# A change to a kernel

A Trainium2 kernel in raw Bass. Each change is traced through the code before it is run; then its result is given, and at the end why.

## The inputs

From the reference program:

~~~python
kernel_name = 'mk_decoder_postln_d2_seqx_r8_708a22'
~~~

The reference program's inputs, by name, type and shape:

~~~text
x: float32 [32, 128, 128]
ctx_1024: float32 [32, 128, 128]
mask_BxS2_bk0: bool [32, 128]
L0_attn_norm_w: float32 [128]
L0_attn_in_proj_w: float32 [772, 128]
L0_attn_conv_w: float32 [256, 4]
L0_attn_conv_b: float32 [256]
L0_attn_A_log: float32 [4]
L0_attn_D: float32 [4]
L0_attn_dt_bias: float32 [4]
L0_attn_out_proj_w: float32 [128, 256]
L0_xattn_Wq: float32 [128, 128]
L0_xattn_bq: float32 [128]
L0_xattn_Wk: float32 [128, 128]
L0_xattn_bk: float32 [128]
L0_xattn_Wo: float32 [128, 128]
L0_xattn_bo: float32 [128]
L0_ffn_gate_w: float32 [128, 8]
L0_ffn_w1: float32 [8, 128, 512]
L0_ffn_w2: float32 [8, 512, 128]
L1_attn_W_qkv: float32 [128, 384]
L1_attn_W_out: float32 [128, 128]
L1_attn_b_out: float32 [128]
L1_xattn_Wq: float32 [128, 128]
L1_xattn_bq: float32 [128]
L1_xattn_Wk: float32 [128, 128]
L1_xattn_bk: float32 [128]
L1_xattn_Wv: float32 [128, 128]
L1_xattn_bv: float32 [128]
L1_xattn_Wo: float32 [128, 128]
L1_xattn_bo: float32 [128]
L1_ffn_Wg: float32 [128, 6]
L1_ffn_bg: float32 [6]
L1_ffn_W1: float32 [6, 128, 256]
L1_ffn_b1: float32 [6, 256]
L1_ffn_W2: float32 [6, 256, 128]
L1_ffn_b2: float32 [6, 128]
~~~

## The kernel

This version passes the check below. Parts that the changes do not touch are left out, as marked.

~~~python
from contextlib import ExitStack
import concourse.bass as bass
from concourse import mybir
ALU = mybir.AluOpType
ACT = mybir.ActivationFunctionType
AX = mybir.AxisListType
F32 = mybir.dt.float32
BF16 = mybir.dt.bfloat16
U8 = mybir.dt.uint8
U32 = mybir.dt.uint32
P = 128
GB = 4
W = GB * P
LANES = 2
HS, PD = 4, 64
NE0, HID0, CAP = 8, 512, 32
FT0 = HID0 // P
NH, HD = 16, 8
NE1, HID1 = 6, 256
FT1 = HID1 // P
SLOTS = 6
KROWS = SLOTS * HD
SHIFT0 = 2 * KROWS
SROWS = SHIFT0 + 4
MASKED = -1e30
LN_EPS, RMS_EPS, DEN_EPS = 1e-5, 1e-6, 1e-6
TINY = 2.0 ** -26
N_CONSTANTS = 10
SEQUENCES = {
    "mamba_pe": "m_xt m_xs0 m_xs1 m_b m_c m_dtt m_gram m_dt m_z0 m_z1 m_xhr0 m_xhr1 m_out",
    "mamba_act": "m_xt_sb m_b_sb m_c_sb m_dtt_sb m_tanh0 m_tanh1 m_dt_exp m_dt_ln m_tz0 m_tz1",
    "mamba_dve": "m_stats m_moments m_sq m_ms m_norm m_tap00 m_tap01 m_tap02 m_tap03 m_tap10 m_tap11 m_tap12 m_tap13"
                 " m_xh0 m_xh1 m_gram_sb m_dt_sb m_dt_abs m_dt_one m_dt_den m_dt_rec m_dt_ratio m_dt_log1p m_dt_done"
                 " m_decay m_half m_sz0 m_sz1 m_dtx0 m_dtx1 m_skip0 m_skip1 m_gate0 m_gate1",
    "norm_dve": " ".join(f"n{n}_res n{n}_stats n{n}_mom n{n}_eps n{n}_done" for n in range(6)),
    "norm_pool": "m_rstd n0_rstd n1_rstd n2_rstd n3_rstd n4_rstd n5_rstd",
    "cross_pe": "c_kt c_xt c_q c_scores c_pt c_ot c_out",
    "cross_act": "c_kt_sb c_xt_sb c_q_sb c_exp c_ot_sb",
    "cross_dve": "c_mask c_max c_rsum c_pt_sb",
    "resid_pool": "m_twice c_resid l_resid x_resid",
    "choice_pe": "f_xt f_gt f_g f_pt f_bc f_rows f_xi f_down0 f_down1 f_add",
    "choice_act": "f_xt_sb f_gt_sb f_gexp f_xi_sb1 f_y_sb0 f_y_sb1 f_add_sb",
    "choice_dve": "f_gmax f_gsub f_gsum f_grec f_prob f_pt_sb"
                  + "".join(f" f_topv{r} f_topi{r} f_topw{r}" for r in range(CAP // 8)) + " f_idx f_idxm f_rowsel f_onehot f_rows_sb f_scat f_xi_sb0",
    "linear_pe": "l_xt l_q l_kv0 l_kv1 l_kv l_num l_at l_out",
    "linear_act": "l_xt_sb l_eq l_ek l_v l_at_sb",
    "linear_dve": "l_qmin l_qf l_kmin l_kf l_kvm l_zm l_den l_rec l_att",
    "heads_pe": "x_k x_v x_xt x_q x_nmt x_out",
    "heads_act": "x_k_sb x_k_h x_xt_sb x_q_sb x_q_h",
    "heads_dve": "x_v_sb x_k_r1 x_k_m x_k_l x_q_r1 x_q_m x_q_l x_nm_h x_nm_l x_rden x_att",
    "heads_pool": "x_zero",
    "mixture_pe": "e_xt e_gt e_g e_ct e_b2",
    "mixture_act": "e_xt_sb e_gt_sb e_exp e_ct_sb",
    "mixture_dve": "e_g_sb e_above e_equal e_tied e_rank1 e_rank e_sel e_max e_sub e_msel e_sum e_rec e_comb e_acc0",
}
COUNTED = {"m_rd": GB, "m_seg": GB, "m_yb": GB, "m_l": GB, "m_mix": GB, "f_up": NE0, "f_act": NE0,
           "x_a": 4 * GB, "x_amax": 4 * GB, "x_b": 4 * GB, "x_p": 4 * GB, "x_pv": 4 * GB,
           "e_up": NE1 * FT1, "e_act": NE1 * FT1, "e_down": NE1, "e_acc": NE1 - 1}
def decoder(nc, x, ctx_r, ctx_t, mask, w, out):
    pairs = x.shape[1] // (W * LANES)
    stack = ExitStack()
    def sb(name, shape, dt=F32):
        return stack.enter_context(nc.sbuf_tensor(name, shape, dt))
    with stack:
        sequence = {q: [stack.enter_context(nc.semaphore(f"{q}{g}")) for g in range(LANES)] for q in SEQUENCES}
        counted = {name: stack.enter_context(nc.semaphore(name)) for name in COUNTED}
        constants = stack.enter_context(nc.semaphore("constants"))
        scaled = stack.enter_context(nc.semaphore("scaled"))
        home = {step: (q, n) for q, steps in SEQUENCES.items() for n, step in enumerate(steps.split())}
        taken = {(q, g): [] for q in SEQUENCES for g in range(LANES)}
        def at(i, g, step):
            q, n = home[step]
            return sequence[q][g], i * len(SEQUENCES[q].split()) + (n + 1)
        def sig(step, g):
            q, _ = home[step]
            taken[q, g].append(step)
            assert taken[q, g] == SEQUENCES[q].split()[:len(taken[q, g])], (step, taken[q, g])
            return sequence[q][g]
        weights_in = stack.enter_context(nc.semaphore("weights_in"))
        inputs_in = [stack.enter_context(nc.semaphore(f"inputs_in{g}")) for g in range(LANES)]
        rows_moved = [stack.enter_context(nc.semaphore(f"rows_moved{g}")) for g in range(LANES)]
        parts_out = [stack.enter_context(nc.semaphore(f"parts_out{g}")) for g in range(LANES)]
        parts_in = [stack.enter_context(nc.semaphore(f"parts_in{g}")) for g in range(LANES)]
        shift_out = [stack.enter_context(nc.semaphore(f"shift_out{g}")) for g in range(LANES)]
        shift_in = [stack.enter_context(nc.semaphore(f"shift_in{g}")) for g in range(LANES)]
        stored = [stack.enter_context(nc.semaphore(f"stored{g}")) for g in range(LANES)]
        wt = {name: sb("w_" + name, list(ap.shape)) for name, ap in w.items()
              if name not in ("xbo0", "xbo1", "lbo", "xbv", "negA")}
        bcast = {name: sb("w_" + name, [P, ap.shape[0]]) for name, ap in w.items()
                 if name in ("xbo0", "xbo1", "lbo", "xbv", "negA")}
        n_weights = len(w)
        ident = sb("ident", [P, P])
        tri = sb("tri", [P, P])
        strict = sb("strict", [P, P])
        ones_row = sb("ones_row", [32, P], BF16)
        head_mask = sb("head_mask", [P, P])
        head_cols = sb("head_cols", [P, NH])
        ones_of_head = sb("ones_of_head", [P, 4, 32])
        tok_id = sb("tok_id", [P, 1])
        tok_row = sb("tok_row", [P, P])
        own_col = sb("own_col", [32, 32])
        own_quarter = sb("own_quarter", [32, 4])
        own_row = sb("own_row", [32, GB, 2])
        before = sb("before", [P, NE1, NE1])
        neg_half = sb("neg_half", [P, GB])
        a_half = sb("a_half", [P, 2])
        neg_a = sb("neg_a", [P, HS])
        wq_scaled_bias = sb("wq_scaled_bias", [P, 1])
        neg_a_exp = sb("neg_a_exp", [P, HS])
        ones4 = sb("ones4", [P, GB, 1])
        spare = sb("spare", [P, 1])
        pool_made = stack.enter_context(nc.semaphore("pool_made"))
        def lane(name, shape, dt=F32):
            return [sb(f"{name}{g}", shape, dt) for g in range(LANES)]
        def seqs(ap):
            return ap.rearrange("p (b n) -> p b n", b=GB)
        def flat(ap):
            return ap[:].rearrange("p b n -> p (b n)")
        def spread(ap, axis, count):
            v = ap.unsqueeze(axis)
            return v.broadcast_to(tuple(v.shape[:axis]) + (count,) + tuple(v.shape[axis + 1:]))
        X = lane("X", [P, GB, P])
        CR = lane("CR", [P, GB, P])
        CT = lane("CT", [P, GB, P])
        MK = lane("MK", [1, W], U8)
        MB = lane("MB", [1, W], BF16)
        R = lane("R", [P, GB, P])
        T = lane("T", [P, GB, P])
        A03 = lane("A03_", [P, 4, W])
        A47 = lane("A47_", [P, 4, W])
        A = [[seqs((A03 if n < 4 else A47)[g][:, n % 4, :]) for g in range(LANES)] for n in range(8)]
        VM = [A47[g][:].rearrange("p b (h m) -> p b h m", m=32) for g in range(LANES)]
        B16 = lane("B16", [P, W], BF16)
        HFW = lane("HF_", [P, 4, W])
        HF = [[HFW[g][:, 2 * n:2 * n + 2, :] for g in range(LANES)] for n in range(2)]
        HTW = lane("HT_", [P, 2, W])
        HT = [[HTW[g][:, n, :].rearrange("p (f n) -> p f n", f=FT0) for g in range(LANES)] for n in range(2)]
        PTW = lane("PT_", [P, 2, W])
        PT = [[PTW[g][:, n, :].rearrange("p (h n) -> p h n", h=4) for g in range(LANES)] for n in range(2)]
        PARTS = [[(HTW if n < 4 else PTW)[g][:, (n % 4) // 2, (n % 2) * (W // 2):(n % 2 + 1) * (W // 2)].bitcast(BF16)
                  for g in range(LANES)] for n in range(6)]
        g8 = [HTW[g][0:8, 0, :] for g in range(LANES)]
        cT = [HTW[g][0:NE1, 1, :] for g in range(LANES)]
        idxm = [HTW[g][0:32, 1, :].bitcast(BF16).rearrange("p (c k) -> p c k", k=CAP) for g in range(LANES)]
        HFF = [HFW[g][:].rearrange("p a n -> p (a n)") for g in range(LANES)]
        vx = [HFF[g][:, 0:GB * (P + 2)].rearrange("p (b n) -> p b n", b=GB) for g in range(LANES)]
        r144 = [HFF[g][:, 2 * W:2 * W + GB * (P + NH)].rearrange("p (b n) -> p b n", b=GB) for g in range(LANES)]
        QS = lane("QS", [SROWS, NH // 2, 2, W], BF16)
        KS = lane("KS", [SROWS, NH // 2, W], BF16)
        st6 = lane("st6", [P, GB, 6])
        mv = lane("mv", [P, GB, 2])
        sm = [lane(f"sm{n}_", [P, 64]) for n in range(8)]
        small = [lane(f"small{n}_", [32, P]) for n in range(5)]
        topv = lane("topv", [32, CAP])
        topi = lane("topi", [32, CAP], U32)
        nmp = [[HTW[g][0:NH, n, 0:W // 2].bitcast(BF16) for g in range(LANES)] for n in range(2)]
        bank = [[stack.enter_context(nc.psum_tensor(f"bank{g}{k}", [P, W], F32)) for k in range(4)]
                for g in range(LANES)]
        q_parts = [nc.dram_tensor(f"q_parts{g}", [SLOTS, P, W], BF16, kind="Internal").ap() for g in range(LANES)]
        k_parts = [nc.dram_tensor(f"k_parts{g}", [SLOTS, P, W], BF16, kind="Internal").ap() for g in range(LANES)]
        s_parts = [nc.dram_tensor(f"s_parts{g}", [2, NH, W], BF16, kind="Internal").ap() for g in range(LANES)]
        def apart(eng):
            eng.nop(nofuse=True)
        def expert_cols(g, n):
            return A47[g][:, 2:4, :].rearrange("p t (e b k) -> p (t e) b k", e=4, b=GB)[:, :, 2 * n:2 * n + 2, :]
        def bank_experts(g, n):
            return bank[g][n][:].rearrange("p (b e k) -> p e b k", b=2, k=CAP)
        def nth(i, g, step, k):
            return i * (LANES * COUNTED[step]) + (g * COUNTED[step] + k + 1)
        block = stack.enter_context(nc.Block())
        @block.sync
        def _(sp):
            for name, ap in w.items():
                dst, src = (bcast[name], ap.partition_broadcast(P)) if name in bcast else (wt[name], ap)
                sp.dma_start(dst[:], src).then_inc(weights_in, 16)
            with sp.Fori(0, pairs, 1) as i:
                def load(g):
                    sp.wait_ge(stored[g], i * 16)
                    cols = bass.ds(i * (LANES * W) + g * W, W)
                    sp.dma_start(X[g][:].rearrange("p b n -> p (b n)"), x[:, cols]).then_inc(inputs_in[g], 16)
                    sp.dma_start(CR[g][:].rearrange("p b n -> p (b n)"), ctx_r[:, cols]).then_inc(inputs_in[g], 16)
                    sp.dma_start(flat(CT[g]), ctx_t[:, cols]).then_inc(inputs_in[g], 16)
                    sp.dma_start(MK[g][:], mask[:, cols]).then_inc(inputs_in[g], 16)
                def move_expert_rows(g):
                    for half in range(2):
                        sp.wait_ge(*at(i, g, f"f_y_sb{half}"))
                        for b in range(GB):
                            for q in range(4):
                                sp.dma_start(A[4 + half][g][32 * q:32 * q + 32, b, :],
                                             A[2 + half][g][32 * b:32 * b + 32, q, :]).then_inc(rows_moved[g], 16)
                def stack_parts(g):
                    for side, names, dram in (("k", "hmhmlh", k_parts[g]), ("q", "hhmmhl", q_parts[g])):
                        sp.wait_ge(*at(i, g, f"x_{side}_l"))
                        for s, part in enumerate(names):
                            src = PARTS["hml".index(part) + (3 if side == "k" else 0)][g]
                            sp.dma_start(dram[s], src[:]).then_inc(parts_out[g], 16)
                    sp.wait_ge(parts_out[g], i * (12 * 16) + 12 * 16)
                    kd = k_parts[g].rearrange("s (d r j) n -> (s d) r j n", d=HD, j=2)
                    qd = q_parts[g].rearrange("s (d r j) n -> (s d) r j n", d=HD, j=2)
                    for j in range(2):
                        rows = slice(KROWS * j, KROWS * j + KROWS)
                        sp.dma_start(KS[g][rows], kd[:, :, j]).then_inc(parts_in[g], 16)
                        sp.dma_start(QS[g][rows, :, j], qd[:, :, j]).then_inc(parts_in[g], 16)
                def stack_shift(g):
                    sp.wait_ge(*at(i, g, "x_nm_l"))
                    for n in range(2):
                        sp.dma_start(s_parts[g][n], nmp[n][g][:]).then_inc(shift_out[g], 16)
                    sp.wait_ge(shift_out[g], i * 32 + 32)
                    sd = s_parts[g].rearrange("n (r j) m -> n r j m", j=2)
                    for j in range(2):
                        rows = slice(SHIFT0 + 2 * j, SHIFT0 + 2 * j + 2)
                        sp.dma_start(QS[g][rows, :, j], sd[:, :, j]).then_inc(shift_in[g], 16)
                def store(g):
                    sp.wait_ge(*at(i, g, "n5_done"))
                    sp.dma_start(out[:, bass.ds(i * (LANES * W) + g * W, W)],
                                 flat(X[g])).then_inc(stored[g], 16)
                for step in (load, move_expert_rows, stack_parts, stack_shift, store):
                    for g in range(LANES):
                        step(g)
            for g in range(LANES):
                sp.wait_ge(stored[g], 16 * pairs)
        @block.tensor
        def _(pe):
            pe.wait_ge(constants, N_CONSTANTS)
            pe.wait_ge(weights_in, 16 * n_weights)
            with pe.Fori(0, pairs, 1) as i:
                mm, tr = pe.matmul, pe.transpose
                def to_c(g, k, src, step):
                    for b in range(GB):
                        last = tr(bank[g][k][:, b * P:(b + 1) * P], src[:, b, :], ident[:])
                    last.then_inc(sig(step, g), 1)
                def wide(g, k, lhsT, rhs, step):
                    mm(bank[g][k][0:lhsT.shape[1], :], lhsT, rhs, start=True, stop=True).then_inc(sig(step, g), 1)
                def m_xt(g):
                    pe.wait_ge(*at(i, g, "m_norm"))
                    to_c(g, 0, R[g], "m_xt")
                def m_proj(g):
                    pe.wait_ge(*at(i, g, "m_xt_sb"))
                    t = flat(T[g])
                    wide(g, 1, wt["inT"][:, 256:384], t, "m_xs0")
                    wide(g, 2, wt["inT"][:, 384:512], t, "m_xs1")
                    wide(g, 3, wt["inT"][:, 512:640], t, "m_b")
                    wide(g, 0, wt["inT"][:, 640:768], t, "m_c")
                def m_gates(g):
                    t = flat(T[g])
                    pe.wait_ge(*at(i, g, "m_b_sb"))
                    wide(g, 3, wt["inT"][:, 768:772], t, "m_dtt")
                    pe.wait_ge(*at(i, g, "m_c_sb"))
                    for b in range(GB):
                        last = mm(bank[g][0][:, b * P:(b + 1) * P], A[0][g][:, b, :], A[1][g][:, b, :],
                                  start=True, stop=True)
                    last.then_inc(sig("m_gram", g), 1)
                    pe.wait_ge(*at(i, g, "m_dtt_sb"))
                    apart(pe)
                    for b in range(GB):
                        last = tr(bank[g][3][:, b * HS:(b + 1) * HS], g8[g][0:HS, b * P:(b + 1) * P], ident[0:HS, 0:HS])
                    last.then_inc(sig("m_dt", g), 1)
                def m_z(g):
                    t = flat(T[g])
                    pe.wait_ge(*at(i, g, "m_xh0"))
                    wide(g, 1, wt["inT"][:, 0:128], t, "m_z0")
                    pe.wait_ge(*at(i, g, "m_xh1"))
                    wide(g, 2, wt["inT"][:, 128:256], t, "m_z1")
                def m_rows(g):
                    pe.wait_ge(*at(i, g, "m_gram_sb"))
                    to_c(g, 0, A[2][g], "m_xhr0")
                    pe.wait_ge(*at(i, g, "m_dt_sb"))
                    to_c(g, 3, A[3][g], "m_xhr1")
                def m_scan(g):
                    pe.wait_ge(*at(i, g, "m_dtx1"))
                    for b in range(GB):
                        pe.wait_ge(counted["m_rd"], nth(i, g, "m_rd", b))
                        if b >= 2:
                            pe.wait_ge(counted["m_l"], nth(i, g, "m_l", b - 2))
                        mm(bank[g][b % 2][:], strict[:], PTW[g][:, b % 2, :],
                           start=True, stop=True).then_inc(counted["m_seg"], 1)
                        if b >= 1:
                            m_head_rows(g, b - 1)
                    m_head_rows(g, GB - 1)
                def m_head_rows(g, b):
                    pe.wait_ge(counted["m_mix"], nth(i, g, "m_mix", b))
                    for h in range(HS):
                        rows = slice(PD * (h % 2), PD * (h % 2) + PD)
                        last = mm(bank[g][2 + h // 2][rows, b * P:(b + 1) * P],
                                  A[4 + h // 2][g][:, b, PD * (h % 2):PD * (h % 2) + PD],
                                  HT[b % 2][g][:, h, :], start=True, stop=True)
                    last.then_inc(counted["m_yb"], 1)
                def m_out(g):
                    pe.wait_ge(*at(i, g, "m_gate1"))
                    for b in range(GB):
                        for c in range(2):
                            last = mm(bank[g][0][:, b * P:(b + 1) * P], A[6 + c][g][:, b, :],
                                      wt["outT"][:, c, :], start=(c == 0), stop=(c == 1))
                    last.then_inc(sig("m_out", g), 1)
                def c_kt(g):
                    pe.wait_ge(*at(i, g, "m_skip1"))
                    wide(g, 3, wt["wk0"][:], flat(CT[g]), "c_kt")
                def c_q(g):
                    pe.wait_ge(*at(i, g, "n0_done"))
                    to_c(g, 0, X[g], "c_xt")
                    pe.wait_ge(*at(i, g, "c_xt_sb"))
                    wide(g, 1, wt["wq0"][:], flat(T[g]), "c_q")
                def c_scores(g):
                    pe.wait_ge(*at(i, g, "c_mask"))
                    pe.wait_ge(*at(i, g, "c_q_sb"))
                    mm(bank[g][2][:], ones_row[0:1, :], MB[g][:], start=True, stop=False, skip_group_check=True)
                    for b in range(GB):
                        last = mm(bank[g][2][:, b * P:(b + 1) * P], A[1][g][:, b, :], A[0][g][:, b, :],
                                  start=False, stop=True, skip_group_check=True)
                    last.then_inc(sig("c_scores", g), 1)
                def c_pt(g):
                    pe.wait_ge(*at(i, g, "c_exp"))
                    to_c(g, 3, A[2][g], "c_pt")
                def c_ot(g):
                    pe.wait_ge(*at(i, g, "c_pt_sb"))
                    for b in range(GB):
                        last = mm(bank[g][0][:, b * P:(b + 1) * P], CR[g][:, b, :], A[3][g][:, b, :],
                                  start=True, stop=True)
                    last.then_inc(sig("c_ot", g), 1)
                def rows_times(g, k, lhs, rhs, step):
                    for b in range(GB):
                        last = mm(bank[g][k][:, b * P:(b + 1) * P], lhs[:, b, :], rhs, start=True, stop=True)
                    last.then_inc(sig(step, g), 1)
                def c_out(g):
                    pe.wait_ge(*at(i, g, "c_ot_sb"))
                    rows_times(g, 1, A[4][g], wt["wo0"][:], "c_out")
                def f_gate(g):
                    pe.wait_ge(*at(i, g, "n1_done"))
                    to_c(g, 0, X[g], "f_xt")
                    pe.wait_ge(*at(i, g, "f_xt_sb"))
                    wide(g, 1, wt["gate"][:], flat(T[g]), "f_gt")
                def f_gate_rows(g):
                    pe.wait_ge(*at(i, g, "f_gt_sb"))
                    apart(pe)
                    for b in range(GB):
                        last = tr(bank[g][2][:, b * NE0:(b + 1) * NE0], g8[g][0:NE0, b * P:(b + 1) * P],
                                  ident[0:NE0, 0:NE0])
                    last.then_inc(sig("f_g", g), 1)
                def f_prob_t(g):
                    pe.wait_ge(*at(i, g, "f_prob"))
                    tr(bank[g][3][0:32, 0:P], sm[2][g][:, 0:32], ident[:]).then_inc(sig("f_pt", g), 1)
# ... lines 342 to 351 left out
                def f_gather(g):
                    pe.wait_ge(*at(i, g, "f_onehot"))
                    for b in range(GB):
                        for n in range(2):
                            last = mm(bank[g][b // 2][:, (b % 2) * 256 + n * P:(b % 2) * 256 + n * P + P], X[g][:, b, :],
                                      A[n][g][:, :, b * CAP:(b + 1) * CAP], start=True, stop=True)
                    last.then_inc(sig("f_xi", g), 1)
# ... lines 359 to 371 left out
                def f_down(g, e):
                    pe.wait_ge(counted["f_act"], nth(i, g, "f_act", e))
                    for f in range(FT0):
                        last = mm(bank[g][2 + e // 4][:, (e % 4) * P:(e % 4 + 1) * P], HT[e % 2][g][:, f, :],
                                  wt["w2"][:, e, f, :], start=(f == 0), stop=(f == FT0 - 1))
                    if e % 4 == 3:
                        last.then_inc(sig(f"f_down{e // 4}", g), 1)
                def f_add(g):
                    pe.wait_ge(*at(i, g, "f_scat"))
                    pe.wait_ge(rows_moved[g], i * (32 * 16) + 32 * 16)
                    for b in range(GB):
                        for h in range(2):
                            last = mm(bank[g][0][:, b * P:(b + 1) * P], HFW[g][:, h, b * P:(b + 1) * P], A[4 + h][g][:, b, :],
                                      start=(h == 0), stop=(h == 1))
                    last.then_inc(sig("f_add", g), 1)
                def l_q(g):
                    pe.wait_ge(*at(i, g, "n2_done"))
                    to_c(g, 0, X[g], "l_xt")
                    pe.wait_ge(*at(i, g, "l_xt_sb"))
                    wide(g, 1, wt["lqkv"][:, 0:P], flat(T[g]), "l_q")
                    for b in range(GB):
                        last = mm(bank[g][2 + b // 2][:, (b % 2) * 256:(b % 2) * 256 + 256], T[g][:, b, :],
# ... lines 394 to 396 left out
                def l_kv(g):
                    pe.wait_ge(*at(i, g, "l_kf"))
                    pe.wait_ge(*at(i, g, "l_v"))
                    for b in range(GB):
                        last = mm(bank[g][2 + b // 2][:, (b % 2) * 256:(b % 2) * 256 + P + 1], A[1][g][:, b, :],
                                  vx[g][:, b, 0:P + 1], start=True, stop=True)
                    last.then_inc(sig("l_kv", g), 1)
                def l_num(g):
                    pe.wait_ge(*at(i, g, "l_zm"))
                    for b in range(GB):
                        last = mm(bank[g][b // 2][:, (b % 2) * 256:(b % 2) * 256 + P + NH], A[0][g][:, b, :],
                                  r144[g][:, b, :], start=True, stop=True)
                    last.then_inc(sig("l_num", g), 1)
                def l_at(g):
                    pe.wait_ge(*at(i, g, "l_att"))
                    to_c(g, 2, A[2][g], "l_at")
                def l_out(g):
                    pe.wait_ge(*at(i, g, "l_at_sb"))
                    rows_times(g, 3, A[3][g], wt["lout"][:], "l_out")
                def x_k(g):
                    pe.wait_ge(*at(i, g, "l_att"))
                    wide(g, 0, wt["wk1"][:], flat(CT[g]), "x_k")
                    rows_times(g, 1, CT[g], wt["wv1"][:], "x_v")
                def x_q(g):
                    pe.wait_ge(*at(i, g, "n3_done"))
                    to_c(g, 2, X[g], "x_xt")
                    pe.wait_ge(*at(i, g, "x_xt_sb"))
                    wide(g, 3, wt["wq1"][:], flat(T[g]), "x_q")
                def x_max(g):
                    pe.wait_ge(parts_in[g], i * (4 * 16) + 4 * 16)
# ... lines 427 to 438 left out
                def x_nmt(g):
                    pe.wait_ge(counted["x_amax"], nth(i, g, "x_amax", 4 * GB - 1))
                    for b in range(GB):
                        last = tr(bank[g][0][0:NH, b * P:(b + 1) * P], sm[0][g][:, b * NH:(b + 1) * NH], ident[:])
                    last.then_inc(sig("x_nmt", g), 1)
# ... lines 444 to 469 left out
                def x_out(g):
                    pe.wait_ge(*at(i, g, "x_att"))
                    rows_times(g, 0, A[3][g], wt["wo1"][:], "x_out")
                def e_gate(g):
                    pe.wait_ge(*at(i, g, "n4_done"))
                    to_c(g, 0, X[g], "e_xt")
                    pe.wait_ge(*at(i, g, "e_xt_sb"))
                    wide(g, 1, wt["wg"][:], flat(T[g]), "e_gt")
                def e_gate_rows(g):
                    pe.wait_ge(*at(i, g, "e_gt_sb"))
                    apart(pe)
                    for b in range(GB):
                        last = tr(bank[g][2][:, b * NE1:(b + 1) * NE1], g8[g][0:NE1, b * P:(b + 1) * P],
                                  ident[0:NE1, 0:NE1])
                    last.then_inc(sig("e_g", g), 1)
                def e_bias(g):
                    pe.wait_ge(*at(i, g, "e_comb"))
                    for b in range(GB):
                        last = tr(bank[g][2][0:NE1, b * P:(b + 1) * P], sm[6][g][:, b * NE1:(b + 1) * NE1], ident[:])
                    last.then_inc(sig("e_ct", g), 1)
                    pe.wait_ge(*at(i, g, "e_ct_sb"))
                    rows_times(g, 3, seqs(cT[g]), wt["b2"][:], "e_b2")
                def e_experts(g):
                    pe.wait_ge(*at(i, g, "e_acc0"))
                    for e in range(NE1 + 1):
                        if e < NE1:
                            for f in range(FT1):
# ... lines 497 to 499 left out
                                mm(bank[g][n % 2][:], wt["we1"][:, e, f * P:(f + 1) * P],
                                   flat(T[g]), start=True, stop=True).then_inc(counted["e_up"], 1)
                        if e >= 1:
                            e_down(g, e - 1)
# ... lines 504 to 519 left out
        def _(dve):
            def const(ins):
                ins.then_inc(constants, 1)
            const(dve.memset(ones_row[:], 1.0))
            const(dve.memset(neg_half[:], -0.5))
# ... lines 525 to 531 left out
            const(dve.tensor_scalar(neg_a[:], neg_a_exp[:], -1.0, None, ALU.mult))
            dve.wait_ge(constants, N_CONSTANTS)
            with dve.Fori(0, pairs, 1) as i:
                def rsum(out_, in_, op=ALU.add, negate=False):
                    return dve.tensor_reduce(out_, in_, AX.X, op, negate=negate)
# ... lines 537 to 545 left out
                def norm_stats(n):
                    def step(g):
                        dve.wait_ge(*at(i, g, f"n{n}_res"))
                        stats_steps(g, R[g], f"n{n}").then_inc(sig(f"n{n}_mom", g), 1)
                        dve.wait_ge(*at(i, g, f"n{n}_mom"))
                        dve.tensor_scalar(sm[7][g][:, 0:GB], mv[g][:, :, 1], LN_EPS, None,
                                          ALU.add).then_inc(sig(f"n{n}_eps", g), 1)
                    return step
                def norm_rows(n):
                    def step(g):
                        dve.wait_ge(*at(i, g, f"n{n}_rstd"))
                        for b in range(GB):
                            last = dve.tensor_scalar(X[g][:, b, :], R[g][:, b, :], mv[g][:, b, 0:1],
                                                     sm[6][g][:, b:b + 1], ALU.subtract, ALU.mult)
                        last.then_inc(sig(f"n{n}_done", g), 1)
                    return step
                def res(n, k, produced, resid=None):
                    def step(g):
                        dve.wait_ge(*at(i, g, produced))
                        if resid:
                            dve.wait_ge(*at(i, g, resid))
                        dve.tensor_tensor(flat(R[g]), bank[g][k][:], flat(R[g]),
                                          ALU.add).then_inc(sig(f"n{n}_res", g), 1)
                    return step
# ... lines 570 to 578 left out
                def m_norm(g):
                    dve.wait_ge(*at(i, g, "m_rstd"))
                    for b in range(GB):
                        last = dve.tensor_scalar(R[g][:, b, :], X[g][:, b, :], sm[6][g][:, b:b + 1], None, ALU.mult)
                    last.then_inc(sig("m_norm", g), 1)
# ... lines 584 to 593 left out
                def m_silu(g):
                    for c in range(2):
                        dve.wait_ge(*at(i, g, f"m_tanh{c}"))
                        dve.scalar_tensor_tensor(A[2 + c][g], seqs(HFW[g][:, 1 + c, :]), 1.0, A[6 + c][g],
                                                 ALU.add, ALU.mult).then_inc(sig(f"m_xh{c}", g), 1)
# ... lines 599 to 666 left out
                def m_res(g):
                    dve.wait_ge(*at(i, g, "m_out"))
                    dve.wait_ge(*at(i, g, "m_twice"))
                    dve.scalar_tensor_tensor(R[g][:], seqs(bank[g][0][:]), 0.5, R[g][:],
                                             ALU.mult, ALU.add).then_inc(sig("n0_res", g), 1)
                def c_mask(g):
                    dve.tensor_scalar(MB[g][:], MK[g][:], MASKED, None, ALU.mult).then_inc(sig("c_mask", g), 1)
                def c_max(g):
                    dve.wait_ge(*at(i, g, "c_scores"))
                    rsum(sm[0][g][:, 0:GB], seqs(bank[g][2][:]), ALU.max, negate=True).then_inc(sig("c_max", g), 1)
                def c_rsum(g):
                    dve.wait_ge(*at(i, g, "c_exp"))
                    dve.reciprocal(sm[2][g][:, 0:GB], sm[1][g][:, 0:GB]).then_inc(sig("c_rsum", g), 1)
                def c_pt(g):
                    dve.wait_ge(*at(i, g, "c_pt"))
                    dve.tensor_copy(A[3][g], seqs(bank[g][3][:])).then_inc(sig("c_pt_sb", g), 1)
# ... lines 683 to 690 left out
                def f_max(g):
                    dve.wait_ge(*at(i, g, "f_g"))
                    gate = bank[g][2][:, 0:32].rearrange("p (b e) -> p b e", b=GB)
                    rsum(sm[0][g][:, 0:GB], gate, ALU.max).then_inc(sig("f_gmax", g), 1)
                    dve.wait_ge(*at(i, g, "f_gmax"))
                    dve.tensor_tensor(sm[1][g][:, 0:32].rearrange("p (b e) -> p b e", b=GB), gate,
                                      spread(sm[0][g][:, 0:GB], 2, NE0), ALU.subtract).then_inc(sig("f_gsub", g), 1)
# ... lines 698 to 744 left out
                def f_gathered(g):
                    dve.wait_ge(*at(i, g, "f_xi"))
                    dve.tensor_copy(expert_cols(g, 0), bank_experts(g, 0)).then_inc(sig("f_xi_sb0", g), 1)
                def f_res(g):
                    dve.wait_ge(*at(i, g, "f_add_sb"))
                    dve.tensor_tensor(flat(R[g]), flat(X[g]), B16[g][:], ALU.add).then_inc(sig("n2_res", g), 1)
                def l_feat(g):
                    dve.wait_ge(*at(i, g, "l_eq"))
# ... lines 753 to 805 left out
                def split(g, side, n, full, rest):
                    dve.wait_ge(*at(i, g, f"x_{side}_h"))
                    dve.tensor_tensor(flat(rest[g]), flat(full[g]), PARTS[n][g], ALU.subtract)\
                       .then_inc(sig(f"x_{side}_r1", g), 1)
                    dve.wait_ge(*at(i, g, f"x_{side}_r1"))
                    dve.tensor_copy(PARTS[n + 1][g], flat(rest[g])).then_inc(sig(f"x_{side}_m", g), 1)
                    dve.wait_ge(*at(i, g, f"x_{side}_m"))
                    dve.tensor_tensor(PARTS[n + 2][g], flat(rest[g]), PARTS[n + 1][g], ALU.subtract)\
                       .then_inc(sig(f"x_{side}_l", g), 1)
                def x_qparts(g):
                    split(g, "q", 0, A[0], A[3])
                def x_max(g):
                    for n in range(4 * GB):
                        b, c = n // 4, n % 4
                        dve.wait_ge(counted["x_a"], nth(i, g, "x_a", n))
                        rsum(sm[0][g][:, b * NH + 4 * c:b * NH + 4 * c + 4], seqs(bank[g][n % 4][:]), ALU.max,
                             negate=True).then_inc(counted["x_amax"], 1)
                def x_shift(g):
                    dve.wait_ge(*at(i, g, "x_nmt"))
                    dve.tensor_copy(nmp[0][g][:], bank[g][0][0:NH, :]).then_inc(sig("x_nm_h", g), 1)
                    dve.wait_ge(*at(i, g, "x_nm_h"))
                    dve.tensor_tensor(nmp[1][g][:], bank[g][0][0:NH, :], nmp[0][g][:], ALU.subtract)\
                       .then_inc(sig("x_nm_l", g), 1)
                def x_div(g):
                    dve.wait_ge(counted["x_pv"], nth(i, g, "x_pv", 4 * GB - 1))
                    dve.reciprocal(A[2][g], seqs(bank[g][3][:])).then_inc(sig("x_rden", g), 1)
                    dve.wait_ge(*at(i, g, "x_rden"))
                    dve.tensor_tensor(A[3][g], seqs(bank[g][2][:]), A[2][g], ALU.mult).then_inc(sig("x_att", g), 1)
# ... lines 834 to 869 left out
                def e_acc0(g):
                    dve.wait_ge(*at(i, g, "e_b2"))
                    dve.tensor_tensor(flat(R[g]), bank[g][3][:], flat(X[g]), ALU.add).then_inc(sig("e_acc0", g), 1)
                def e_acc(g):
                    for e in range(NE1):
# ... lines 875 to 894 left out
        def _(act):
            act.wait_ge(weights_in, 16 * n_weights)
            act.activation(neg_a_exp[:], bcast["negA"][:], ACT.Exp).then_inc(scaled, 1)
            act.wait_ge(constants, N_CONSTANTS)
            with act.Fori(0, pairs, 1) as i:
                def move(dst, k, step, produced, bias=None, scale=1.0, rows=P):
                    def run(g):
                        act.wait_ge(*at(i, g, produced))
                        kw = {} if bias is None else {"bias": bias}
                        act.activation(dst(g), bank[g][k][0:rows, :], ACT.Identity if bias is not None else ACT.Copy,
                                       scale=scale, **kw).then_inc(sig(step, g), 1)
                    return run
                def m_xt(g):
                    act.wait_ge(*at(i, g, "m_xt"))
                    act.activation(flat(T[g]), bank[g][0][:], ACT.Copy, scale=wt["normw"][:, 0:1])\
                       .then_inc(sig("m_xt_sb", g), 1)
                def m_tanh(g):
                    for c in range(2):
                        act.wait_ge(*at(i, g, f"m_tap{c}3"))
                        act.activation(HFW[g][:, 1 + c, :], A47[g][:, 2 + c, :], ACT.Tanh, scale=0.5)\
                           .then_inc(sig(f"m_tanh{c}", g), 1)
                def m_dt_exp(g):
                    act.wait_ge(*at(i, g, "m_dt_abs"))
                    act.activation(sm[2][g][:, 0:16], sm[1][g][:, 0:16], ACT.Exp, scale=-1.0)\
                       .then_inc(sig("m_dt_exp", g), 1)
                def m_dt_ln(g):
                    act.wait_ge(*at(i, g, "m_dt_one"))
                    act.activation(sm[1][g][:, 0:16], sm[3][g][:, 0:16], ACT.Ln).then_inc(sig("m_dt_ln", g), 1)
                def m_tz(g):
                    for c in range(2):
                        act.wait_ge(*at(i, g, f"m_z{c}"))
                        act.activation(HFW[g][:, 3 if c == 0 else 1, :], bank[g][1 + c][:], ACT.Tanh, scale=0.5)\
                           .then_inc(sig(f"m_tz{c}", g), 1)
                def m_l(g):
                    for b in range(GB):
                        act.wait_ge(counted["m_seg"], nth(i, g, "m_seg", b))
                        if b >= 2:
                            act.wait_ge(counted["m_mix"], nth(i, g, "m_mix", b - 2))
                        act.activation(HFW[g][:, 2 + b % 2, :], bank[g][b % 2][:], ACT.Exp).then_inc(counted["m_l"], 1)
                def c_exp(g):
                    act.wait_ge(*at(i, g, "c_max"))
                    for b in range(GB):
                        last = act.activation(A[2][g][:, b, :], bank[g][2][:, b * P:(b + 1) * P], ACT.Exp,
                                              bias=sm[0][g][:, b:b + 1], accum_out=sm[1][g][:, b:b + 1])
                    last.then_inc(sig("c_exp", g), 1)
                def f_gexp(g):
                    act.wait_ge(*at(i, g, "f_gsub"))
                    act.activation(sm[3][g][:, 0:32], sm[1][g][:, 0:32], ACT.Exp).then_inc(sig("f_gexp", g), 1)
                def f_gathered(g):
                    act.wait_ge(*at(i, g, "f_xi"))
                    act.activation(expert_cols(g, 1), bank_experts(g, 1), ACT.Copy).then_inc(sig("f_xi_sb1", g), 1)
                def f_gelu(g):
                    for e in range(NE0):
                        act.wait_ge(counted["f_up"], nth(i, g, "f_up", e))
                        act.activation(HTW[g][:, e % 2, :], bank[g][e % 2][:], ACT.Gelu_apprx_tanh)\
                           .then_inc(counted["f_act"], 1)
                        if e == 4:
                            move(lambda g: A03[g][:, 2, :], 2, "f_y_sb0", "f_down0")(g)
                    move(lambda g: A03[g][:, 3, :], 3, "f_y_sb1", "f_down1")(g)
                def l_exps(g):
                    act.wait_ge(*at(i, g, "l_q"))
                    act.activation(A47[g][:, 0, :], bank[g][1][:], ACT.Exp).then_inc(sig("l_eq", g), 1)
                    for n in range(2):
                        act.wait_ge(*at(i, g, f"l_kv{n}"))
                        kv = bank[g][2 + n][:].rearrange("p (b n) -> p b n", b=2)
                        last = act.activation(A[5][g][:, 2 * n:2 * n + 2, :], kv[:, :, 0:P], ACT.Exp)
                    last.then_inc(sig("l_ek", g), 1)
                    act.wait_ge(*at(i, g, "f_add"))
                    for n in range(2):
                        kv = bank[g][2 + n][:].rearrange("p (b n) -> p b n", b=2)
                        act.activation(vx[g][:, 2 * n:2 * n + 2, 0:P], kv[:, :, P:2 * P], ACT.Copy)
                    act.activation(vx[g][:, :, P:P + 1], ones4[:], ACT.Copy).then_inc(sig("l_v", g), 1)
                def x_k(g):
                    move(lambda g: A03[g][:, 1, :], 0, "x_k_sb", "x_k", wt["xbk1"][:, 0:1])(g)
                    act.wait_ge(*at(i, g, "x_k_sb"))
                    act.activation(PARTS[3][g], A03[g][:, 1, :], ACT.Copy).then_inc(sig("x_k_h", g), 1)
                def x_q(g):
                    move(lambda g: A03[g][:, 0, :], 3, "x_q_sb", "x_q", wq_scaled_bias[:, 0:1], HD ** -0.5)(g)
                    act.wait_ge(*at(i, g, "x_q_sb"))
                    act.activation(PARTS[0][g], A03[g][:, 0, :], ACT.Copy).then_inc(sig("x_q_h", g), 1)
                def x_p(g):
                    for n in range(4 * GB):
                        act.wait_ge(counted["x_b"], nth(i, g, "x_b", n))
                        if n >= 2:
                            act.wait_ge(counted["x_pv"], nth(i, g, "x_pv", n - 2))
                        act.activation(PTW[g][:, n % 2, :], bank[g][n % 2][:], ACT.Exp).then_inc(counted["x_p"], 1)
                def e_exp(g):
                    act.wait_ge(*at(i, g, "e_sub"))
                    act.activation(sm[5][g][:, 0:24], sm[4][g][:, 0:24], ACT.Exp).then_inc(sig("e_exp", g), 1)
                def e_gelu(g):
                    for e in range(NE1):
                        for f in range(FT1):
                            n = FT1 * e + f
                            act.wait_ge(counted["e_up"], nth(i, g, "e_up", n))
                            if e >= 2:
                                act.wait_ge(counted["e_down"], nth(i, g, "e_down", e - 2))
                            act.activation(HFW[g][:, 2 * (e % 2) + f, :], bank[g][n % 2][:], ACT.Gelu,
                                           bias=wt["b1"][:, n:n + 1]).then_inc(counted["e_act"], 1)
                def tile_of(n):
                    return lambda g: A03[g][:, n, :] if n < 4 else A47[g][:, n - 4, :]
                t_of = lambda g: flat(T[g])
                for step in (m_xt, move(tile_of(0), 3, "m_b_sb", "m_b"), move(tile_of(1), 0, "m_c_sb", "m_c"),
                             move(lambda g: g8[g][0:HS, :], 3, "m_dtt_sb", "m_dtt", wt["dtb"][:, 0:1], rows=HS),
                             m_tanh, m_dt_exp, m_dt_ln, m_tz, m_l,
                             move(tile_of(0), 3, "c_kt_sb", "c_kt", wt["xbk0"][:, 0:1]), move(t_of, 0, "c_xt_sb", "c_xt"),
                             move(tile_of(1), 1, "c_q_sb", "c_q", wt["xbq0"][:, 0:1]), c_exp,
                             move(tile_of(4), 0, "c_ot_sb", "c_ot"), move(t_of, 0, "f_xt_sb", "f_xt"),
                             move(lambda g: g8[g][0:NE0, :], 1, "f_gt_sb", "f_gt", rows=NE0), f_gexp, f_gathered,
                             f_gelu, move(lambda g: B16[g][:], 0, "f_add_sb", "f_add"),
                             move(t_of, 0, "l_xt_sb", "l_xt"), l_exps, move(tile_of(3), 2, "l_at_sb", "l_at"),
                             x_k, move(t_of, 2, "x_xt_sb", "x_xt"), x_q, x_p, move(t_of, 0, "e_xt_sb", "e_xt"),
                             move(lambda g: g8[g][0:NE1, :], 1, "e_gt_sb", "e_gt", wt["bg"][:, 0:1], rows=NE1), e_exp,
                             move(lambda g: cT[g], 2, "e_ct_sb", "e_ct", rows=NE1), e_gelu):
                    for g in range(LANES):
                        step(g)
        @block.gpsimd
        def _(pool):
            step_of = [0]
            def const(ins, wait=False):
                ins.then_inc(constants, 1)
            def made(ins):
                step_of[0] += 1
                ins.then_inc(pool_made, 1)
                pool.wait_ge(pool_made, step_of[0])
            def fill(tile_, value):
                made(pool.memset(tile_, value))
            def keep(tile_, pattern, compare, base, channel, fill_=0.0):
                made(pool.affine_select(out=tile_, in_=tile_, pattern=pattern, compare_op=compare, fill=fill_,
                                        base=base, channel_multiplier=channel))
            for t in (ident, tri, strict, head_mask, head_cols):
                fill(t[:], 1.0)
            keep(ident[:], [[1, P]], ALU.is_equal, 0, -1)
            keep(tri[:], [[1, P]], ALU.is_ge, 0, -1)
            keep(strict[:], [[-1, P]], ALU.is_gt, 0, 1)
            heads = head_mask[:].rearrange("p (h q) -> p h q", h=NH)
            keep(heads, [[-HD, NH], [0, HD]], ALU.is_ge, 0, 1)
            keep(heads, [[HD, NH], [0, HD]], ALU.is_ge, HD - 1, -1)
            keep(head_cols[:], [[-HD, NH]], ALU.is_ge, 0, 1)
            keep(head_cols[:], [[HD, NH]], ALU.is_ge, HD - 1, -1)
            fill(ones_of_head[:], 0.0)
            for c in range(4):
                fill(ones_of_head[:, c, HD * c:HD * c + HD], 1.0)
            made(pool.iota(tok_id[:], pattern=[[0, 1]], base=0, channel_multiplier=1,
                           allow_small_or_imprecise_dtypes=True))
            made(pool.iota(tok_row[:], pattern=[[1, P]], base=0, channel_multiplier=0,
                           allow_small_or_imprecise_dtypes=True))
            fill(own_col[:], 1.0)
            keep(own_col[:].rearrange("p (e b) -> p e b", b=GB), [[-1, NE0], [-NE0, GB]], ALU.is_equal, 0, 1)
            fill(own_row[:], 1.0)
            keep(own_row[:], [[-NE0, GB], [-4, 2]], ALU.is_ge, 0, 1)
            keep(own_row[:], [[NE0, GB], [4, 2]], ALU.is_ge, 3, -1)
            fill(own_quarter[:], 0.0)
            for m in range(NE0):
                keep(own_quarter[:], [[-1, 4]], ALU.not_equal, -4 * m, 1, 1.0)
            fill(before[:], 1.0)
            keep(before[:], [[1, NE1], [-1, NE1]], ALU.is_gt, 0, 0)
            fill(ones4[:], 1.0)
            last = pool.memset(spare[:], 0.0)
            last.then_inc(constants, 1)
            pool.wait_ge(constants, N_CONSTANTS)
            with pool.Fori(0, pairs, 1) as i:
                def rstd(name, produced):
                    def step(g):
                        pool.wait_ge(*at(i, g, produced))
                        pool.tensor_tensor(sm[6][g][:, 0:GB], sm[7][g][:, 0:GB], neg_half[:], ALU.pow)\
                            .then_inc(sig(name, g), 1)
                    return step
                def m_twice(g):
                    pool.wait_ge(*at(i, g, "m_xt_sb"))
                    apart(pool)
                    pool.tensor_scalar(flat(R[g]), flat(X[g]), 2.0, 0.0, ALU.mult, ALU.add)\
                        .then_inc(sig("m_twice", g), 1)
                def m_rd(g):
                    pool.wait_ge(*at(i, g, "m_decay"))
                    for b in range(GB):
                        if b >= 2:
                            pool.wait_ge(counted["m_seg"], nth(i, g, "m_seg", b - 2))
                        apart(pool)
                        for h in range(HS):
                            last = pool.tensor_scalar(PT[b % 2][g][:, h, :], tri[:],
                                                      sm[5][g][:, b * HS + h:b * HS + h + 1], 0.0, ALU.mult, ALU.add)
                        last.then_inc(counted["m_rd"], 1)
                def resid(name, ready, bias):
                    def step(g):
                        pool.wait_ge(*at(i, g, ready))
                        pool.tensor_tensor(R[g][:], X[g][:], spread(bcast[bias][:], 1, GB), ALU.add)\
                            .then_inc(sig(name, g), 1)
                    return step
                def x_zero(g):
                    pool.wait_ge(*at(i, g, "l_kf"))
                    apart(pool)
                    pool.memset(A47[g][:].rearrange("p b n -> p (b n)"), 0.0).then_inc(sig("x_zero", g), 1)
                for step in (rstd("m_rstd", "m_ms"), m_twice, m_rd, rstd("n0_rstd", "n0_eps"),
                             resid("c_resid", "n0_done", "xbo0"), rstd("n1_rstd", "n1_eps"),
                             rstd("n2_rstd", "n2_eps"), resid("l_resid", "n2_done", "lbo"), x_zero,
                             rstd("n3_rstd", "n3_eps"), resid("x_resid", "n3_done", "xbo1"),
                             rstd("n4_rstd", "n4_eps"), rstd("n5_rstd", "n5_eps")):
                    for g in range(LANES):
                        step(g)
def kernel(**a):
    import numpy as np
    import concourse.bacc as bacc
    from concourse.bass_utils import run_bass_kernel_spmd
    f = {k: np.asarray(v) for k, v in a.items()}
    col = lambda v: v.reshape(-1, 1)
    rows = lambda v, n: v.reshape(n, P, -1).transpose(1, 0, 2)
    order = np.array([HD * (4 * (pos % 4) + pos // 4) + d for d in range(HD) for pos in range(NH)])
    w = {
        "normw": col(f["L0_attn_norm_w"]), "inT": f["L0_attn_in_proj_w"].T,
        "convw": rows(f["L0_attn_conv_w"], 2), "convb": rows(f["L0_attn_conv_b"], 2)[:, :, 0],
        "negA": f["L0_attn_A_log"], "D2": np.repeat(f["L0_attn_D"], PD).reshape(2, P).T,
        "dtb": col(f["L0_attn_dt_bias"]), "outT": rows(f["L0_attn_out_proj_w"].T, 2),
        "wq0": f["L0_xattn_Wq"].T, "xbq0": col(f["L0_xattn_bq"]), "wk0": f["L0_xattn_Wk"].T,
        "xbk0": col(f["L0_xattn_bk"]), "wo0": f["L0_xattn_Wo"].T, "xbo0": f["L0_xattn_bo"],
        "gate": f["L0_ffn_gate_w"], "w1": f["L0_ffn_w1"].transpose(1, 0, 2),
        "w2": f["L0_ffn_w2"].reshape(NE0, FT0, P, P).transpose(2, 0, 1, 3),
        "lqkv": f["L1_attn_W_qkv"], "lout": f["L1_attn_W_out"], "lbo": f["L1_attn_b_out"],
        "wq1": f["L1_xattn_Wq"][order].T, "xbq1": col(f["L1_xattn_bq"][order]),
        "wk1": f["L1_xattn_Wk"][order].T, "xbk1": col(f["L1_xattn_bk"][order]),
        "wv1": f["L1_xattn_Wv"].T, "xbv": f["L1_xattn_bv"], "wo1": f["L1_xattn_Wo"].T, "xbo1": f["L1_xattn_bo"],
        "wg": f["L1_ffn_Wg"], "bg": col(f["L1_ffn_bg"]), "we1": f["L1_ffn_W1"].transpose(1, 0, 2),
        "b1": f["L1_ffn_b1"].reshape(NE1 * FT1, P).T,
        "we2": f["L1_ffn_W2"].reshape(NE1, FT1, P, P).transpose(2, 0, 1, 3), "b2": f["L1_ffn_b2"],
    }
    x, ctx = f["x"], f["ctx_1024"]
    nb = x.shape[0]
    arrays = {
        "in_x": x.transpose(1, 0, 2).reshape(P, nb * P), "in_ctx": ctx.transpose(1, 0, 2).reshape(P, nb * P),
        "in_ctxT": ctx.transpose(2, 0, 1).reshape(P, nb * P),
        "in_mask": f["mask_BxS2_bk0"].reshape(1, nb * P),
    }
    arrays.update({"in_w_" + k: v for k, v in w.items()})
    arrays = {k: np.ascontiguousarray(v) for k, v in arrays.items()}
    nc = bacc.Bacc("TRN2", target_bir_lowering=False, num_devices=1)
    t = {k: nc.dram_tensor(k, v.shape, mybir.dt.from_np(v.dtype), kind="ExternalInput").ap() for k, v in arrays.items()}
    out = nc.dram_tensor("out", (P, nb * P), F32, kind="ExternalOutput").ap()
    decoder(nc, t["in_x"], t["in_ctx"], t["in_ctxT"], t["in_mask"], {k: t["in_w_" + k] for k in w}, out)
    r = run_bass_kernel_spmd(nc, [arrays], core_ids=[0])
    y = r.results[0]["out"]
    return y.reshape(P, nb, P).transpose(1, 0, 2)
~~~

## The check

Each version is built for the chip and then run in the instruction-level simulator with its race detector on. The run must end, and the outputs must be finite and agree with the reference within bounds. A version can fail by a data race, a semaphore race, a deadlock, NaN or inf, wrong values, a read of memory that it has not written, or a refusal by the build. The simulator fills memory that was never written with NaN and refuses most reads of bytes that still belong to an earlier tile.

## Change 1, to the kernel above

~~~diff
--- before.py
+++ after.py
@@ -11,7 +11,7 @@
 P = 128
 GB = 4
 W = GB * P
-LANES = 2
+LANES = 1
 HS, PD = 4, 64
 NE0, HID0, CAP = 8, 512, 32
 FT0 = HID0 // P
@@ -25,7 +25,7 @@
 MASKED = -1e30
 LN_EPS, RMS_EPS, DEN_EPS = 1e-5, 1e-6, 1e-6
 TINY = 2.0 ** -26
-N_CONSTANTS = 10
+N_CONSTANTS = 6 + 2 * LANES
 SEQUENCES = {
     "mamba_pe": "m_xt m_xs0 m_xs1 m_b m_c m_dtt m_gram m_dt m_z0 m_z1 m_xhr0 m_xhr1 m_out",
     "mamba_act": "m_xt_sb m_b_sb m_c_sb m_dtt_sb m_tanh0 m_tanh1 m_dt_exp m_dt_ln m_tz0 m_tz1",
@@ -83,7 +83,7 @@
         parts_in = [stack.enter_context(nc.semaphore(f"parts_in{g}")) for g in range(LANES)]
         shift_out = [stack.enter_context(nc.semaphore(f"shift_out{g}")) for g in range(LANES)]
         shift_in = [stack.enter_context(nc.semaphore(f"shift_in{g}")) for g in range(LANES)]
-        stored = [stack.enter_context(nc.semaphore(f"stored{g}")) for g in range(LANES)]
+        lane_free = [stack.enter_context(nc.semaphore(f"lane_free{g}")) for g in range(LANES)]
         wt = {name: sb("w_" + name, list(ap.shape)) for name, ap in w.items()
               if name not in ("xbo0", "xbo1", "lbo", "xbv", "negA")}
         bcast = {name: sb("w_" + name, [P, ap.shape[0]]) for name, ap in w.items()
@@ -108,7 +108,7 @@
         wq_scaled_bias = sb("wq_scaled_bias", [P, 1])
         neg_a_exp = sb("neg_a_exp", [P, HS])
         ones4 = sb("ones4", [P, GB, 1])
-        spare = sb("spare", [P, 1])
+        spare = sb("spare", [P, 1 + LANES])
         pool_made = stack.enter_context(nc.semaphore("pool_made"))
         def lane(name, shape, dt=F32):
             return [sb(f"{name}{g}", shape, dt) for g in range(LANES)]
@@ -175,7 +175,7 @@
                 sp.dma_start(dst[:], src).then_inc(weights_in, 16)
             with sp.Fori(0, pairs, 1) as i:
                 def load(g):
-                    sp.wait_ge(stored[g], i * 16)
+                    sp.wait_ge(lane_free[g], i * 16 + 16)
                     cols = bass.ds(i * (LANES * W) + g * W, W)
                     sp.dma_start(X[g][:].rearrange("p b n -> p (b n)"), x[:, cols]).then_inc(inputs_in[g], 16)
                     sp.dma_start(CR[g][:].rearrange("p b n -> p (b n)"), ctx_r[:, cols]).then_inc(inputs_in[g], 16)
@@ -213,12 +213,12 @@
                 def store(g):
                     sp.wait_ge(*at(i, g, "n5_done"))
                     sp.dma_start(out[:, bass.ds(i * (LANES * W) + g * W, W)],
-                                 flat(X[g])).then_inc(stored[g], 16)
+                                 flat(X[g])).then_inc(lane_free[g], 16)
                 for step in (load, move_expert_rows, stack_parts, stack_shift, store):
                     for g in range(LANES):
                         step(g)
             for g in range(LANES):
-                sp.wait_ge(stored[g], 16 * pairs)
+                sp.wait_ge(lane_free[g], 16 * pairs + 16)
         @block.tensor
         def _(pe):
             pe.wait_ge(constants, N_CONSTANTS)
@@ -1049,8 +1049,9 @@
             fill(before[:], 1.0)
             keep(before[:], [[1, NE1], [-1, NE1]], ALU.is_gt, 0, 0)
             fill(ones4[:], 1.0)
-            last = pool.memset(spare[:], 0.0)
-            last.then_inc(constants, 1)
+            pool.memset(spare[:, 0:1], 0.0).then_inc(constants, 1)
+            for g in range(LANES):
+                pool.memset(spare[:, g + 1:g + 2], 0.0).then_inc(lane_free[g], 16)
             pool.wait_ge(constants, N_CONSTANTS)
             with pool.Fori(0, pairs, 1) as i:
                 def rstd(name, produced):
~~~

### Trace

1. Hunks in order.
- `LANES = 2` becomes 1: every `lane(...)` buffer, every `bank[g][k]`, the per-lane semaphores, `pairs`, the `cols` stride and `nth`.
- `N_CONSTANTS = 10` becomes `6 + 2 * LANES`: the threshold of `constants` on PE, DVE, ACT and Pool.
- `stored` becomes `lane_free`, one semaphore per lane.
- `spare` grows from `[P, 1]` to `[P, 1 + LANES]`, now [128, 2].
- `load` waits for `i * 16 + 16` in place of `i * 16`.
- `store` increments `lane_free[g]` by 16.
- The closing wait becomes `16 * pairs + 16`.
- Pool: the `constants` memset narrows to `spare[:, 0:1]`; one memset per lane on `spare[:, g + 1:g + 2]` adds 16 to `lane_free[g]`.

2. Geometry. `pairs = x.shape[1] // (W * LANES)` is now `x.shape[1] // 512`, twice the old count. Columns for trip i are `i * 512 + 0`, width 512, for x, both contexts, mask and out. Trip 0 covers 0..511, trip 1 covers 512..1023, and the last ends at `512 * pairs`. Any total divisible by 1024 divides by 512, so nothing is skipped or read past the end. PSUM use falls from eight bank tensors to four of 128 x 512 fp32, 2 KiB each. SBUF shrinks by a whole lane; `spare` grows by 4 bytes.

3. Does `constants` reach 8, and mean complete? At two lanes the passing threshold is 10. The printed increments are `ones_row`, `neg_half`, `neg_a` on DVE and one memset on Pool: four. Six more come from the left-out lines 525 to 531, so the lane dependence is not printed. Printed uses constrain it. `a_half` and `wq_scaled_bias` are declared and need a writer. The DMAs of `stack_parts` write `QS[g][rows, :, j]` only for the rows of their own j, and `stack_shift` only its own rows per j; the other halves of QS have no printed writer. `KS` rows from SHIFT0 = 96 to 99 are written by no DMA either. Those are two initialisations per lane. The arithmetic 3 + 2 + 1 + 2 * LANES gives 10 at two lanes and 8 at one. It agrees with both constants, though the lines themselves cannot be confirmed.

4. `lane_free`, first trip. Pool issues, after `fill(ones4[:], 1.0)`, `pool.memset(spare[:, 0:1], 0.0)` and then the g = 0 memset on column 1. The columns are disjoint bytes, and `spare` has no printed reader. SP stands at `sp.wait_ge(lane_free[g], 16)` until the memset completes. Pool needs nothing from SP before that point: its preceding waits are all on `pool_made`, which its own instructions raise. There is no cycle. SP issues the weight DMAs before this wait, so ACT and PE get `weights_in` regardless.

5. Later trips. Trip 0's `store` raises 16 to 32. Trip 1's load waits for 16 + 16 = 32. Trip 2 waits for 48, met after the second store. The last load, i = pairs - 1, waits for `16 * pairs`, and the closing wait is for `16 * pairs + 16`, the Pool 16 plus pairs stores. The counts agree on every trip.

6. Can different increments meet one wait? For the threshold 16, the first store DMA is issued after SP has passed that wait, so only Pool can meet it. For 32, the Pool 16 is already in and only one store is in flight. Partial DMA counts, 17 to 31, reach no threshold. The next store is not issued until the next load's wait has been passed. Each threshold therefore has one possible source, and there is no semaphore race here.

7. Is an engine increment of 16 on a semaphore that a DMA also raises legal? The Trainium skill's overview states that DMA semaphores increment by 16 and compute semaphores by 1, and its DMA page says to dedicate one semaphore to a DMA, which must be 0 at its first DMA use. Here `lane_free` stands at 16 when the first store is issued, and Pool shares it. That departs from the stated practice. The arithmetic effect is still a plain addition: the store on HWDGE posts up to 16 single adds, totalling 16 from whatever base. Whether the builder rejects the value or the sharing is not shown by any printed line. This stays as the main open risk, not a demonstrated failure.

8. Does dropping lane 1 unlock a hazard that its instructions happened to order? Steps run as `for step ...: for g ...`, so neighbours on one engine are now consecutive steps of one lane.
- DVE: `c_rsum` writes `sm[2]`, `c_pt` then waits for PE's `c_pt`; no overlap of operands. In `norm_stats` the read of `mv` follows a wait on `n{n}_mom`. `split` waits on its `_r1` and `_m` between dependent operations. `x_shift` waits on `x_nm_h` and `x_div` on `x_rden`.
- ACT: `x_k` waits on its own `x_k_sb` before reading `A03[g][:, 1, :]`, and `x_q` does likewise.
- PE: `to_c(g, 0, X[g], "c_xt")` is followed by a wait on `c_xt_sb`; `m_gates` waits on `m_b_sb` before reusing bank 3 and `m_dtt_sb` before the transposes there.
- Pool: `c_resid` writes R after `n0_done`, signalled by the DVE read of R. `x_zero` overwrites A47 after `l_kf`; the reads in `l_feat` are left out, but its lane-0 order does not involve lane 1 semaphores in the printed text.

9. Shared counters. `nth` becomes `i * C + k + 1`. For `m_seg`, C = 4: trip 0 gives 1..4, trip 1 gives 5..8. For `x_a`, C = 16: trip 0 gives 1..16, trip 1 gives 17..32. Each printed producer increments C times per trip. In `m_scan`, block b = 2 waits for `m_l` 1 and b = 3 for 2; ACT's `m_l` for b = 2 waits for `m_mix` 1. No wait asks for a later lane. The `sequence` counters are per lane and unchanged.

10. Reuse across trips. PE's next `m_xt` waits for `m_norm`, which needs the new X through `m_stats` (left out). The new load overwrites X only after the store from X has landed at `i * 16 + 16`. CT's last read, `x_k`, and CR's, `c_ot`, both precede `n5_done`, for which the store waits. `c_mask` carries no wait of its own; its MB write in trip i + 1 follows DVE's trip i work, which consumed `c_scores`, and MK's write is behind the input wait in the left-out `m_stats`. One lane loses overlap but no printed ordering.

11. Weighing. The counts close on first, middle and last trips, each threshold of `lane_free` has a single source, and the column arithmetic covers the tensors. The remaining doubts are the Pool increment of 16 on a semaphore shared with DMA, first as a build refusal, and then the unseen lane-dependent constants, which would hang if they fell short of the threshold. The riskiest access is a later load's write to X, closed by `sp.wait_ge(lane_free[g], i * 16 + 16)` against the store of the trip before. The forecast is a pass.

Verdict before the run: it passes the check (chance of passing: 71 in 100).

### Result

The version passed the check.

## Why change 1 passed

A near version deadlocked:

~~~text
DeadlockException: Deadlock detected!
simulate(): machine quiescent with 5 timeline(s) still parked — deadlock:
  The program has branches, so an instruction said to be still to come may never run.
  Core 0: PE is stuck at I-197 (EventSemaphore): constants (Sem138) is 8 and must be >= 10. Everything found on this core that adds to it has run; DVE I-1067 (TensorScalarPtr, kernel.py:532) is the last in program order.
  Core 0: ACT is stuck at I-1795 (RegisterMove, just before kernel.py:909): constants (Sem138) is 8 and must be >= 10. Everything found on this core that adds to it has run; DVE I-1067 (TensorScalarPtr, kernel.py:532) is the last in program order.
[cut]
~~~

From that version to this one:

~~~diff
--- before.py
+++ after.py
@@ -26,5 +26,5 @@
 LN_EPS, RMS_EPS, DEN_EPS = 1e-5, 1e-6, 1e-6
 TINY = 2.0 ** -26
-N_CONSTANTS = 10
+N_CONSTANTS = 6 + 2 * LANES
 SEQUENCES = {
     "mamba_pe": "m_xt m_xs0 m_xs1 m_b m_c m_dtt m_gram m_dt m_z0 m_z1 m_xhr0 m_xhr1 m_out",
~~~

The place most easily broken is the shared start-up threshold. PE, DVE, ACT and Pool all pass `wait_ge(constants, N_CONSTANTS)`, and only the `const(...)` calls and Pool's `spare` memset raise that semaphore. The near version kept `N_CONSTANTS = 10` with one lane. Its run stopped with "constants (Sem138) is 8 and must be >= 10", everything that adds to it having run. The two versions differ only in that line, so `N_CONSTANTS = 6 + 2 * LANES`, which is 8 at `LANES = 1`, is what prevents the hang. In the kernel before the change, ten increments met 10 because two lanes supplied them. The per-lane increments themselves are not printed; likely they are the QS and KS initialisations among the left-out lines.

The renamed `lane_free` also closes. Pool adds 16 once, trip i waits for `i * 16 + 16`, each store adds 16, and the closing wait is `16 * pairs + 16`. Each threshold has one source.

The rule is from the code and the message: a wait is met only if the increments the program issues reach its value.

The Trainium skill's DMA page says a DMA's semaphore should be dedicated and be 0 at first DMA use; here Pool has put 16 in it. The simulator's pass does not settle that on a chip (not run).

The trace in hindsight. The forecast was right. Step 3 decided it: four printed increments, two inferred single ones and an inferred pair per lane gave 10 at two lanes and 8 at one, and the message's 8 confirms the total at one lane. The recount agrees for steps 5 and 6 (thresholds 16, 32, 48 and `16 * pairs + 16`) and step 9 (`m_seg` 1 to 4 then 5 to 8, `x_a` 1 to 16 then 17 to 32). Step 3's split into 3 + 2 + 1 + 2 per lane rested on left-out lines, as did step 10's input wait in `m_stats` and step 8's reads in `l_feat`. The result settles step 7's doubt about a build refusal: an increment of 16 from Pool on a shared semaphore was accepted.

To carry over. When a change alters how many buffer copies a kernel keeps, recount every start-up increment issued per copy against the fixed wait threshold, and when a semaphore gains an initial credit, raise each of its waits, the closing one included, by that credit.
